# A change to a kernel

A Trainium2 kernel in raw Bass. Each change is traced through the code before it is run; then its result is given, and at the end why.

## The inputs

From the reference program:

~~~python
kernel_name = 'mk_perceiver_d1_seqx_r8_ad33a9'
~~~

The reference program's inputs, by name, type and shape:

~~~text
x: float32 [128, 32, 128]
ctx_1024: float32 [128, 257, 128]
L0_xattn_Wq: float32 [128, 128]
L0_xattn_bq: float32 [128]
L0_xattn_Wk: float32 [128, 128]
L0_xattn_bk: float32 [128]
L0_xattn_Wv: float32 [128, 128]
L0_xattn_bv: float32 [128]
L0_xattn_Wo: float32 [128, 128]
L0_xattn_bo: float32 [128]
L0_attn_ln1_g: float32 [128]
L0_attn_ln1_b: float32 [128]
L0_attn_ln2_g: float32 [128]
L0_attn_ln2_b: float32 [128]
L0_attn_tm_mix_k: float32 [128]
L0_attn_tm_mix_v: float32 [128]
L0_attn_tm_mix_r: float32 [128]
L0_attn_tm_Wk: float32 [128, 128]
L0_attn_tm_Wv: float32 [128, 128]
L0_attn_tm_Wr: float32 [128, 128]
L0_attn_time_decay: float32 [128]
L0_attn_time_first: float32 [128]
L0_attn_Wo: float32 [128, 128]
L0_attn_cm_mix_k: float32 [128]
L0_attn_cm_mix_r: float32 [128]
L0_attn_cm_Wk: float32 [128, 512]
L0_attn_cm_Wv: float32 [512, 128]
L0_attn_cm_Wr: float32 [128, 128]
L0_ffn_clip_x: float32 [1]
L0_ffn_clip_down: float32 [1]
L0_ffn_w_gate: float32 [352, 128]
L0_ffn_w_up: float32 [352, 128]
L0_ffn_w_down: float32 [128, 352]
~~~

## The kernel

This version passes the check below. Parts that the changes do not touch are left out, as marked.

~~~python
from contextlib import ExitStack
import concourse.bass as bass
from concourse import mybir
ALU = mybir.AluOpType
ACT = mybir.ActivationFunctionType
F32 = mybir.dt.float32
BF16 = mybir.dt.bfloat16
AX_X = mybir.AxisListType.X
RABSMAX = bass.bass_isa.ReduceOp.max
P = 128
B, S, D = 128, 32, 128
N_CTX = 257
HEADS, HD = 16, 8
CHUNK_B = 16
CHUNKS = B // CHUNK_B
TOK = CHUNK_B * S
TILES = TOK // P
PAIRS = CHUNK_B // 2
I_FFN = 352
I_TILES = [(0, 128), (128, 128), (256, 96)]
# ... lines 21 to 28 left out
W_PARTS = (WQ, WO, W_COLS)
# ... lines 30 to 32 left out
def perceiver_kernel(nc, x, ctx, weights, columns, biases, out):
    x_v = x.rearrange("(c q) s d -> c (q s) d", c=CHUNKS).rearrange("c (j p) d -> c p j d", p=P)
    out_v = out.rearrange("(c q) s d -> c (q s) d", c=CHUNKS).rearrange("c (j p) d -> c p j d", p=P)
    with ExitStack() as stack:
# ... lines 37 to 41 left out
        def sem(name):
            if name not in semaphores:
                semaphores[name] = stack.enter_context(nc.semaphore(name))
            return semaphores[name]
# ... lines 46 to 51 left out
        def carve(phase, shape, dt=F32):
# ... lines 53 to 56 left out
            at = taken[phase]
            taken[phase] += words
            assert taken[phase] <= 64 * 256, (phase, taken[phase])
            flat = arena[:, at:at + words]
# ... lines 61 to 72 left out
        ones_f = sb("ones_f", [P, P])
        ident_b = sb("ident_b", [P, P], BF16)
# ... lines 75 to 103 left out
        down_diag = sb("down_diag", [P, D])
# ... lines 105 to 116 left out
        GU = 2 * 3 * P
# ... lines 118 to 120 left out
        gu_int = k_flat[:, I_FFN:I_FFN + GU // 2].bitcast(BF16)
        down_int = k_flat[:, I_FFN + GU // 2:I_FFN + GU // 2 + I_FFN // 2].bitcast(BF16)
# ... lines 123 to 148 left out
        v_w = mix_buf(TOK)
# ... lines 150 to 166 left out
        h2_diff = sb("h2_diff", [P, CHUNK_B, S])
        mixed2 = sb("mixed2", [P, 2, CHUNK_B, S])
        e_cr = mix_buf(TOK)
        ln_cr = mix_buf(TOK)
        kc_relu = sb("kc_relu", [P, 4, TOK])
        kc = kc_relu
# ... lines 173 to 190 left out
        p_CT, p_K0, p_K1, p_G, p_S, p_0, p_1, p_2 = (
            bank(n) for n in ("p_CT", "p_K0", "p_K1", "p_G", "p_S", "p_0", "p_1", "p_2"))
        p_K = [p_K0, p_K1]
        ZQ_BANK, GATE_BANK, UP_BANK = [p_CT, p_S], [p_K0, p_K1, p_G], [p_0, p_1, p_2]
# ... lines 195 to 207 left out
        def _(sp):
            def load_weights(n):
                first = (0,) + W_PARTS
                sp.dma_start(W[:, first[n]:first[n + 1]], weights[:, first[n]:first[n + 1]]).then_inc(
# ... lines 212 to 274 left out
        def _(pe):
            mm = nc.tensor.matmul
            def bias_mm(psum, which):
                mm(psum[:, :], ones3[:, :], spread(bias_rows[:, which:which + 1, :], 1, 4), start=True, stop=False,
# ... lines 279 to 283 left out
            def ctx_T(c, p):
# ... lines 285 to 287 left out
                transposes(p_CT, lambda j: CTX[:, p % 4, j // 2, j % 2, :], ident).then_inc(sem("CT_ps"), 1)
            def project_K(c, p):
# ... lines 290 to 293 left out
                for j in range(4):
                    last = mm(p_K[p % 2][:, j * P:(j + 1) * P], CT[:, p % 2, j, :], w(WK), start=False,
                              stop=True, skip_group_check=True)
                last.then_inc(sem("K_ps"), 1)
            def make_G(c, p):
# ... lines 299 to 303 left out
                for b in range(2):
                    o = p_G[:, b * P:(b + 1) * P]
                    mm(o, CTX[:, p % 4, b, 0, :], K[:, p % 2, b, 0, :], start=True, stop=False)
                    mm(o, CTX[:, p % 4, b, 1, :], K[:, p % 2, b, 1, :], start=False, stop=False)
                    last = mm(o, left_rows[:, 0, 2 * p + b, :], left_rows[:, 1, 2 * p + b, :], start=False, stop=True)
                last.then_inc(sem("G_ps"), 1)
            def make_scores(c, p):
# ... lines 311 to 314 left out
                for kind in range(2):
                    for b in range(2):
                        at = 256 + kind * CHUNK_B + 2 * p + b
                        mm(p_S[:, at:at + 1], K_fold[:, p % 2, kind, b, :], ones_f[:, 0:1], start=True, stop=True)
                for b in range(2):
                    last = mm(p_S[:, b * P:(b + 1) * P], G[:, p % 2, b, :], w(WV), start=True, stop=True)
# ... lines 321 to 325 left out
            def make_q(c):
                pe.wait_ge(sem("xnT"), c + 1)
                wait(pe, "kc_relu", 4 * c - 8)
                bias_mm(p_0, BQ)
                for j in range(4):
                    last = mm(p_0[:, j * P:(j + 1) * P], xnT[:, j * P:(j + 1) * P], w(WQ), start=False, stop=True,
# ... lines 332 to 337 left out
            def attend(k):
# ... lines 339 to 341 left out
                mm(p_1[:, :], bv_mask[:, :], qks[:, :], start=True, stop=False, skip_group_check=True)
                for b in range(CHUNK_B):
                    last = mm(p_1[:, b * S:(b + 1) * S], scores[:, b, :], qk[:, b * S:(b + 1) * S], start=False,
                              stop=True, skip_group_check=True)
                last.then_inc(sem("oT_ps"), 1)
            def make_y(k):
                pe.wait_ge(sem("oT"), k + 1)
                wait(pe, "kc_relu", 4 * k - 5)
                bias_mm(p_2, BO)
                for j in range(4):
                    last = mm(p_2[:, j * P:(j + 1) * P], oT[:, j * P:(j + 1) * P], w(WO), start=False, stop=True,
                              skip_group_check=True)
                last.then_inc(sem("y_ps"), 1)
            def make_z1T(k, with_q):
                pe.wait_ge(sem("z1"), k + 1)
                if with_q:
                    pe.wait_ge(sem("q"), k + 2)
                transposes(p_0, lambda j: z1[:, j, :], ident).then_inc(sem("z1T_ps"), 1)
            def make_kvr(m, with_qT):
                pe.wait_ge(sem("mixed"), m + 1)
                for n, (psum, wt) in enumerate(((p_1, TMK), (p_2, TMV), (p_0, TMR))):
                    if n == 0:
                        wait(pe, "h2", m)
                    if n == 1:
                        wait(pe, "xB", m)
                    if n == 2 and with_qT:
                        pe.wait_ge(sem("qT"), m + 2)
                    mm(psum[:, :], w(wt), mixed[:, n].rearrange("p b t -> p (b t)"), start=True,
                       stop=True).then_inc(sem("kvr_ps"), 1)
            def make_y2(m, with_k):
                pe.wait_ge(sem("rw"), m + 1)
                if with_k:
                    pe.wait_ge(sem("x1"), m + 2)
                for j in range(4):
                    last = mm(p_2[:, j * P:(j + 1) * P], rw[:, j * P:(j + 1) * P], w(TMO), start=True, stop=True)
                last.then_inc(sem("y2_ps"), 1)
            def make_z2T(m):
                pe.wait_ge(sem("z2"), m + 1)
                wait(pe, "cm_out", m)
                transposes(p_1, lambda j: z2[:, j, :], ident).then_inc(sem("z2T_ps"), 1)
            def make_cr(n, with_m):
                pe.wait_ge(sem("mixed2"), n + 1)
                if with_m:
                    pe.wait_ge(sem("k_w"), n + 2)
                mr = mixed2[:, 1].rearrange("p b t -> p (b t)")
                for j in range(4):
                    last = mm(p_1[:, j * P:(j + 1) * P], mr[:, j * P:(j + 1) * P], w(CMR), start=True, stop=True)
                last.then_inc(sem("cr_ps"), 1)
            def make_ck(n, g, with_m):
                if g == 0 and with_m:
                    pe.wait_ge(sem("v_w"), n + 2)
                elif g == 1 and with_m:
                    pe.wait_ge(sem("e_r"), n + 2)
                elif g >= 2:
                    pe.wait_ge(sem("kc_relu"), 4 * n + g - 1)
                mm(CK_BANK[g][:, :], w(CMK + g * P), mixed2[:, 0].rearrange("p b t -> p (b t)"),
                   start=True, stop=True).then_inc(sem("ck_ps"), 1)
            def make_cv(n, with_q):
                pe.wait_ge(sem("kc"), 4 * n + 4)
                if with_q:
                    pe.wait_ge(sem("xnT"), n + 4)
                for j in range(4):
                    for g in range(4):
# ... lines 405 to 410 stand in the diff
                    if keys:
                        project_K(c, s)
                        if s < PAIRS - 1:
                            ctx_T(c, s + 1)
                        elif more:
                            ctx_T(c + 1, 0)
                        if s >= 1:
                            make_G(c, s - 1)
                    if s == 0 and tail:
                        make_G(k, PAIRS - 1)
                    if keys and s >= 2:
                        make_scores(c, s - 2)
                    if s < 2 and tail:
# ... lines 424 to 443 stand in the diff
                    if s == 2 and third:
                        make_ck(n, 1, second)
                    if s == 2 and first:
                        attend(k)
                    if s == 3 and third:
                        make_ck(n, 3, second)
                    if s == 3 and keys:
# ... lines 451 to 458 stand in the diff
            nc.tensor.transpose(p_0[:, 0:P], left_in[:, :], ident).then_inc(sem("setup_ps"), 1)
            ctx_T(0, 0)
            pe.wait_ge(sem("bias_rows"), 16)
            pe.wait_ge(sem("left_T"), 1)
            mm(p_1[:, 0:D], ones3[:, :], bias_rows[:, BK, :], start=True, stop=False)
            mm(p_1[:, 0:D], left_T[:, :], w(WK), start=False, stop=True).then_inc(sem("setup_ps"), 1)
            pe.wait_ge(sem("left_K"), 1)
            nc.tensor.transpose(p_2[:, 0:P], left_K[:, :], ident).then_inc(sem("setup_ps"), 1)
            pe.wait_ge(sem("bv_diag"), 1)
            mm(p_0[:, 0:P], ones_f[:, :], bv_mask[:, :], start=True, stop=True).then_inc(sem("setup_ps"), 1)
            pe.wait_ge(sem("left_KT"), 1)
            pe.wait_ge(sem("bv_mask"), 1)
            pe.wait_ge(sem("weights_in1"), 16)
            step(0, first=False, second=False, third=False, tail=False)
            step(1, second=False, third=False)
            step(2, third=False)
            with pe.Fori(3, CHUNKS - 1) as c:
                step(c)
# ... lines 477 to 490 stand in the diff
                pe.wait_ge(sem("zq"), c + 1)
                wait(pe, "zqT", c - 1)
                for j in range(4):
                    last = nc.tensor.transpose(ZQ_BANK[c % 2][:, :].bitcast(BF16)[:, j * P:(j + 1) * P],
                                               zq_v[:, c, j * P:(j + 1) * P], ident_b[:, :])
                last.then_inc(sem("zqT_ps"), 1)
            make_zqT(0)
            for c in range(CHUNKS):
                if c + 1 < CHUNKS:
                    make_zqT(c + 1)
                pe.wait_ge(sem("zqT"), c + 1)
                for g, (i0, m) in enumerate(I_TILES):
                    n = 3 * c + g
                    wait(pe, "hidden", n - 2)
                    mm(GATE_BANK[n % 3][0:m, :], gate_T[:, i0:i0 + m], zqT_v[:, c, :], start=True, stop=True)
                    mm(UP_BANK[n % 3][0:m, :], up_T[:, i0:i0 + m], zqT_v[:, c, :], start=True,
                       stop=True).then_inc(sem("gu_ps"), 1)
            down_bank = [p_G, p_2]
            for c in range(CHUNKS):
                pe.wait_ge(sem("hq"), 3 * c + 3)
                wait(pe, "down_read", c - 1)
                for j in range(4):
                    for g, (i0, m) in enumerate(I_TILES):
                        last = mm(down_bank[c % 2][:, j * P:(j + 1) * P], hq[0:m, c % 2, g, j * P:(j + 1) * P],
                                  down_T[0:m, g, :], start=(g == 0), stop=(g == 2))
                last.then_inc(sem("down_ps"), 1)
        @block.scalar
        def _(act):
            A = nc.scalar.activation
            def copy(dst, src):
                return A(dst, src, ACT.Copy)
            def copy_CT(c, p):
                i = PAIRS * c + p
                act.wait_ge(sem("CT_ps"), i + 1)
                wait(act, "K_ps", i - 1)
                copy(CT[:, p % 2].rearrange("p j s -> p (j s)"), p_CT[:, :]).then_inc(sem("CT_sb"), 1)
# ... lines 527 to 537 left out
            def copy_G(c, p):
# ... lines 539 to 541 left out
                copy(G[:, p % 2].rearrange("p b d -> p (b d)"), p_G[:, 0:2 * P]).then_inc(sem("G_sb"), 1)
# ... lines 543 to 573 left out
                copy(v_w[:, :], p_2[:, :]).then_inc(sem("v_w"), 1)
                act.wait_ge(sem("kvr_ps"), 3 * k + 3)
                A(e_r[:, :], p_0[:, :], ACT.Exp, scale=-1.0).then_inc(sem("e_r"), 1)
            def exp_decays(m):
# ... lines 578 to 583 left out
                A(ln_r[:, :], e_r[:, :], ACT.Ln, bias=ones_f[:, 0:1]).then_inc(sem("ln_r"), 1)
# ... lines 585 to 596 left out
            def relu_ck(m, g):
                act.wait_ge(sem("ck_ps"), 4 * m + g + 1)
                if g == 0:
                    wait(act, "cv_ps", m)
                A(kc_relu[:, g], CK_BANK[g][:, :], ACT.Relu).then_inc(sem("kc_relu"), 1)
            def sigmoid_cr(m):
                act.wait_ge(sem("e_cr_cap"), m + 1)
                A(ln_cr[:, :], e_cr[:, :], ACT.Ln, bias=ones_f[:, 0:1]).then_inc(sem("ln_cr"), 1)
# ... lines 605 to 612 left out
            def step(c, keys=True, first=True, second=True, third=True, tail=True, more=True):
                k, m, n = c - 1, c - 2, c - 3
                for s in range(PAIRS):
                    if keys:
                        exp_K(c, s)
                        if s < PAIRS - 1:
                            copy_CT(c, s + 1)
                        elif more:
                            copy_CT(c + 1, 0)
                        if s >= 1:
                            square_K(c, s - 1)
                            copy_G(c, s - 1)
                    if s == 0 and tail:
                        square_K(k, PAIRS - 1)
                        copy_G(k, PAIRS - 1)
                    if s == 0 and tail:
                        copy_qT(k)
                    if s == 0 and third:
                        scale_h2(n)
                    if s == 1 and first:
                        root_k(k)
                    if s == 1 and second:
                        copy_kvr(m)
                    if s == 2 and second:
                        exp_decays(m)
                    if s == 3 and first:
                        copy_oT(k)
                    if s == 4 and second:
                        ln_denominator(m)
                    if s == 4 and third:
                        sigmoid_cr(n)
                    if s == 5 and second:
                        exp_gate(m)
                    if s == 5 and first:
                        keep_x1(k)
                    if s == 7 and first:
                        scale_h1(k)
# ... lines 650 to 657 stand in the diff
                        relu_ck(n, 3)
                    if s == 3 and keys:
                        copy_xnT(c)
                    if s == 4 and keys:
                        exp_q(c)
                    if s == 6 and third:
                        keep_x2(n)
            nc.scalar.preload_act_table_set("natural_log_exp_and_others")
            act.wait_ge(sem("setup_ps"), 1)
            copy(left_T[:, :], p_0[:, 0:P]).then_inc(sem("left_T"), 1)
            copy_CT(0, 0)
            act.wait_ge(sem("columns_in"), 16)
            A(w_decay[:, :], col(C_DECAY), ACT.Exp).then_inc(sem("decay_exp"), 1)
            A(g_scale[:, 0:2], COL[:, C_CLIPX:C_CLIPD + 1], ACT.Exp, scale=-1.0).then_inc(sem("clip_exp"), 1)
            act.wait_ge(sem("setup_ps"), 2)
            A(left_e[:, :], p_1[:, 0:D], ACT.Exp).then_inc(sem("left_exp"), 1)
            act.wait_ge(sem("consts"), 1)
            step(0, first=False, second=False, third=False, tail=False)
            step(1, second=False, third=False)
            step(2, third=False)
            with act.Fori(3, CHUNKS - 1) as c:
                step(c)
            step(CHUNKS - 1, more=False)
            step(CHUNKS, keys=False)
            step(CHUNKS + 1, keys=False, first=False, tail=False)
            step(CHUNKS + 2, keys=False, first=False, second=False, tail=False)
            act.wait_ge(sem("gu_scale"), 1)
            def round_tokens(c):
                A(Z3[:, c, :], Z3[:, c, :], ACT.Identity, bias=round_col[:, :], scale=g_scale[:, 7:8]).then_inc(
                    sem("z_round"), 1)
            def copy_zqT(c):
                act.wait_ge(sem("zqT_ps"), c + 1)
                copy(zqT_v[:, c, :], ZQ_BANK[c % 2][:, :].bitcast(BF16)[:, 0:TOK]).then_inc(sem("zqT"), 1)
            for c in range(3):
                round_tokens(c)
            copy_zqT(0)
            for c in range(CHUNKS):
                for g, (i0, m) in enumerate(I_TILES):
# ... lines 696 to 705 left out
            for n in range(3 * CHUNKS):
                g, c = n % 3, n // 3
                m = I_TILES[g][1]
# ... lines 709 to 712 left out
        def _(ve_):
# ... lines 714 to 731 left out
            def copy_scores(c, p):
# ... lines 733 to 736 left out
                if p == PAIRS - 1:
                    v.tensor_copy(col_sums[:, :, :].rearrange("p k b -> p (k b)"),
                                  p_S[:, 256:256 + 2 * CHUNK_B]).then_inc(sem("col_sums"), 1)
                TT(scores[:, 2 * p:2 * p + 2, :], p_S[:, 0:2 * P].rearrange("p (b e) -> p b e", b=2),
                   spread(w(HEADMASK).rearrange("p (o e) -> p o e", o=1), 1, 2), ALU.mult).then_inc(sem("scores"), 1)
# ... lines 742 to 751 left out
            def centre_scale(n, src, scale, dst, done):
                for j in range(TILES):
                    last = TS(dst(j), src(j), mv[:, n, j, 0:1], scale[:, j:j + 1], ALU.subtract, ALU.mult)
# ... lines 755 to 768 left out
            def norm_q(c):
                ve_.wait_ge(sem("q_inv"), 2 * c + 2)
                TT(q_n[:, :].rearrange("p (h e) -> p h e", e=HD), q[:, :].rearrange("p (h e) -> p h e", e=HD),
                   spread(q_ss[:, 0, :].rearrange("p (h o) -> p h o", o=1), 2, HD), ALU.mult).then_inc(sem("q_n"), 1)
# ... lines 773 to 779 left out
            def scale_q(k):
                ve_.wait_ge(sem("k_norm"), 2 * k + 2)
                ve_.wait_ge(sem("k_ss"), k + 1)
                TT(k_sumn[:, :], k_norm[:, :], col_sums[:, 0, :], ALU.mult).then_inc(sem("k_sumn"), 1)
                ve_.wait_ge(sem("qT"), k + 1)
                TT(seq(qk[:, :]), seq(qT[:, :]), per_seq(k_norm[:, :]), ALU.mult)
                ve_.wait_ge(sem("k_sumn"), k + 1)
                TT(seq(qks[:, :]), seq(qT[:, :]), per_seq(k_sumn[:, :]), ALU.mult).then_inc(sem("qks"), 1)
# ... lines 788 to 800 left out
            def mix(h, diff, columns_, dst, done):
                for n, m in enumerate(columns_):
                    last = STT(dst[:, n], diff[:, :, :], col(m), h[:, :, 0:S], ALU.mult, ALU.add)
# ... lines 804 to 807 left out
            def scan_max(m):
# ... lines 809 to 817 left out
                TS(EX[:, 3], s_w[:, :], 0.0, -1.0, ALU.max, ALU.mult).then_inc(sem("ex_in23"), 1)
                ve_.wait_ge(sem("e_r"), m + 1)
                TS(e_r[:, :], e_r[:, :], LN_BOUND, None, ALU.min).then_inc(sem("e_r_cap"), 1)
            def scan_sums(m):
                ve_.wait_ge(sem("ex01"), m + 1)
                v.memset(seq(EX[:, 0])[:, :, 0:1], 0.0).then_inc(sem("e1b"), 1)
                ve_.wait_ge(sem("ex23"), m + 1)
                v.memset(seq(EX[:, 2])[:, :, 0:1], 1.0)
                v.memset(seq(EX[:, 3])[:, :, 0:1], 0.0).then_inc(sem("e12"), 1)
                ve_.wait_ge(sem("e1b"), m + 1)
                v.tensor_tensor_scan(BB[:, 1:TOK + 1], EX[:, 0], EX[:, 1], 0.0, ALU.mult, ALU.add).then_inc(sem("bb"), 1)
                ve_.wait_ge(sem("bb"), m + 1)
                ve_.wait_ge(sem("e12"), m + 1)
                TT(den[:, :], EX[:, 3], BB[:, 0:TOK], ALU.mult).then_inc(sem("den1"), 1)
                ve_.wait_ge(sem("den1"), m + 1)
                TT(den[:, :], den[:, :], EX[:, 2], ALU.add).then_inc(sem("den"), 1)
            def scan_values(m):
                ve_.wait_ge(sem("ev"), m + 1)
                v.tensor_tensor_scan(AA[:, 1:TOK + 1], EX[:, 0], ev[:, :], 0.0, ALU.mult, ALU.add).then_inc(sem("aa"), 1)
                ve_.wait_ge(sem("aa"), m + 1)
                TT(num1[:, :], EX[:, 3], AA[:, 0:TOK], ALU.mult).then_inc(sem("num1"), 1)
                ve_.wait_ge(sem("num1"), m + 1)
                ve_.wait_ge(sem("num2"), m + 1)
                TT(num[:, :], num1[:, :], num2[:, :], ALU.add).then_inc(sem("num"), 1)
            def make_rw(m):
                ve_.wait_ge(sem("num"), m + 1)
                ve_.wait_ge(sem("gate_inv"), m + 1)
                TT(rw[:, :], num[:, :], ln_r[:, :], ALU.mult).then_inc(sem("rw"), 1)
            def make_xB(m):
                ve_.wait_ge(sem("y2_ps"), m + 1)
                ve_.wait_ge(sem("h_in"), m + 1)
                TT(xB[:, :, :].rearrange("p j d -> p (j d)"), p_2[:, :], h_in[:, :, :].rearrange("p j d -> p (j d)"),
                   ALU.add).then_inc(sem("xB"), 1)
                ve_.wait_ge(sem("xB"), m + 1)
                layer_stats(2, lambda j: xB[:, j, :], m)
            def make_z2(m):
                ve_.wait_ge(sem("rs2"), 2 * m + 2)
                centre_scale(2, lambda j: xB[:, j, :], rs[:, 2, :], lambda j: z2[:, j, :], "z2")
            def mix_h2(m):
                ve_.wait_ge(sem("h2_diff"), m + 1)
                mix(h2, h2_diff, (C_CMK, C_CMR), mixed2, "mixed2")
# ... lines 859 to 864 stand in the diff
                wait(ve_, "x2_kept", m)
                TT(cm_out[:, :], p_1[:, :], e_cr[:, :], ALU.mult).then_inc(sem("cm_out"), 1)
                ve_.wait_ge(sem("cm_out"), m + 1)
                ve_.wait_ge(sem("x1B"), m + 1)
                TT(x2[:, :], cm_out[:, :], X2[:, m, :], ALU.add).then_inc(sem("x2"), 1)
                ve_.wait_ge(sem("x2"), m + 1)
                layer_stats(3, lambda j: x2[:, j * P:(j + 1) * P], m)
            def make_z3(m):
                ve_.wait_ge(sem("rs3"), 2 * m + 2)
                centre_scale(3, lambda j: x2[:, j * P:(j + 1) * P], rs[:, 3, :],
                             lambda j: Z3[:, m, j * P:(j + 1) * P], "z3")
                ve_.wait_ge(sem("z3"), m + 1)
                v.tensor_reduce(z_max[:, bass.ds(m, 1)], Z3[:, m, :], AX_X, ALU.max,
                                apply_absolute_value=True).then_inc(sem("z_max"), 1)
            def step(c, keys=True, first=True, second=True, third=True, tail=True, more=True):
                k, m, n = c - 1, c - 2, c - 3
                for s in range(PAIRS):
                    if keys:
                        make_K(c, s)
                        if s == 3:
                            copy_scores(c, 0)
                        if s >= 3:
                            copy_scores(c, s - 2)
                    if s < 2 and tail:
                        copy_scores(k, PAIRS - 2 + s)
                    if s == 1 and first:
                        sum_k(k)
                    if s == 0 and second:
                        mix_h1(m)
                    if s == 0 and keys:
                        normalise_x(c)
                    if s == 1 and third:
                        mix_h2(n)
                    if s == 1 and second:
                        scan_max(m)
                    if s == 2 and first:
# ... lines 901 to 906 stand in the diff
                        scan_sums(m)
                    if s == 4 and second:
                        scan_values(m)
                    if s == 4 and first:
                        make_x1(k)
                    if s == 5 and second:
# ... lines 913 to 921 stand in the diff
                    if s == 6 and keys:
                        sum_q(c)
                    if s == 7 and second:
                        make_z2(m)
                    if s == 7 and keys:
                        norm_q(c)
                    if s == 7 and third:
                        make_z3(n)
            v.memset(ones_f[:, :], 1.0)
            v.memset(ones3[:, :], 1.0)
            v.memset(half_pow[:, :], -0.5)
            v.memset(eps_layer, EPS_LAYER)
            v.memset(eps_rwkv, EPS_RWKV).then_inc(sem("consts"), 1)
            ve_.wait_ge(sem("biases_in"), 16)
            rest = bias_in
            for part in range(3):
                link(v.tensor_copy(bias_parts[:, part], rest[:, :, :]))
                if part < 2:
                    link(TT(bias_left[:, :, :], rest[:, :, :], bias_parts[:, part, :, :], ALU.subtract))
                    rest = bias_left
            v.memset(all_ones, 1.0).then_inc(sem("bias_parts"), 1)
            v.memset(PP[:, 0:1], FAR)
            v.memset(AA[:, 0:1], 0.0)
            v.memset(BB[:, 0:1], 0.0)
            v.memset(h1[:, :, 0:1], 0.0)
            v.memset(h2[:, :, 0:1], 0.0)
            v.memset(round_col[:, :], ROUND)
            v.memset(h_max[:, :], 0.0)
            ve_.wait_ge(sem("columns_in"), 16)
            ve_.wait_ge(sem("weights_in0"), 16)
            TS(bv_mask[:, :], ident, col(C_BV), None, ALU.mult)
            v.tensor_copy(ident_b[:, :], ident)
            ve_.wait_ge(sem("left_in"), 16)
            ve_.wait_ge(sem("left_exp"), 1)
            link(TS(left_e, left_e, 1.0, -1.0, ALU.min, ALU.add))
# ... lines 957 to 972 left out
            TT(left_KT2[:, :], left_KT[:, :], left_KT[:, :], ALU.mult).then_inc(sem("left_KT"), 1)
            ve_.wait_ge(sem("weights_in1"), 16)
            ve_.wait_ge(sem("setup_ps"), 4)
            TT(bv_mask[:, :], p_0[:, 0:P], w(HEADMASK), ALU.mult).then_inc(sem("bv_mask"), 1)
            ve_.wait_ge(sem("decay_exp"), 1)
            link(TS(w_decay[:, :], w_decay[:, :], -1.0, None, ALU.mult))
            link(TS(decay_row[:, :, :], seq(all_ones), w_decay[:, 0:1], None, ALU.mult))
            link(v.memset(decay_row[:, :, 0:1], FAR))
            def weight_integers():
                gu = w(GATE, GU).rearrange("p (g d) -> p g d", d=P)
                ve_.wait_ge(sem("weights_in2"), 16)
                v.tensor_reduce(w_max[:, 0:6], gu, AX_X, ALU.max, apply_absolute_value=True)
                link(v.tensor_reduce(w_max[:, 6:7], w(DOWN, I_FFN), AX_X, ALU.max, apply_absolute_value=True))
                link(TS(w_scale[:, 0:7], w_max[:, 0:7], 1.0 / QMAX, None, ALU.mult))
                link(v.reciprocal(w_inv[:, 0:7], w_scale[:, 0:7]))
                for g in range(6):
                    m = I_TILES[g % 3][1]
                    TS(gu_whole[0:m, g * P:(g + 1) * P], gu[0:m, g, :], w_inv[0:m, g:g + 1], ROUND, ALU.mult, ALU.add)
                link(TS(down_whole, w(DOWN, I_FFN), w_inv[:, 6:7], ROUND, ALU.mult, ALU.add))
                for g in range(6):
                    m = I_TILES[g % 3][1]
                    TS(gu_int[0:m, g * P:(g + 1) * P], gu_whole[0:m, g * P:(g + 1) * P], ROUND, None, ALU.subtract)
                TS(down_diag[:, :], ident, w_scale[:, 6:7], None, ALU.mult)
                TS(down_int, down_whole, ROUND, None, ALU.subtract).then_inc(sem("weight_ints"), 1)
            def keep_weight_integers():
                ve_.wait_ge(sem("wT_ps"), 1)
                v.tensor_copy(gate_T[:, 0:I_FFN], p_CT[:, :].bitcast(BF16)[:, 0:I_FFN])
                v.tensor_copy(up_T[:, 0:I_FFN], p_G[:, :].bitcast(BF16)[:, 0:I_FFN])
                for g, (_, m) in enumerate(I_TILES):
                    v.tensor_copy(down_T[0:m, g, :], p_S[:, :].bitcast(BF16)[0:m, g * P:(g + 1) * P])
                v.tensor_copy(down_scale[:, :], p_K0[:, 0:P]).then_inc(sem("down_scale"), 1)
            step(0, first=False, second=False, third=False, tail=False)
            step(1, second=False, third=False)
            step(2, third=False)
            with ve_.Fori(3, CHUNKS - 1) as c:
# ... lines 1008 to 1016 stand in the diff
            v.tensor_reduce(g_scale[:, 4:5], z_max[:, :], AX_X, ALU.max).then_inc(sem("z_max_row"), 1)
            link(TS(g_scale[:, 2:4], g_scale[:, 0:2], 1.0, None, ALU.add))
            link(v.reciprocal(g_scale[:, 2:4], g_scale[:, 2:4]))
            ve_.wait_ge(sem("z_max_all"), 1)
            link(TS(g_scale[:, 6:7], g_scale[:, 5:6], g_scale[:, 2:3], 1.0 / QMAX, ALU.mult, ALU.mult))
            link(v.reciprocal(g_scale[:, 7:8], g_scale[:, 6:7]))
            for g, (_, m) in enumerate(I_TILES):
                TS(gu_scale[0:m, g, 0:1], w_scale[0:m, g:g + 1], g_scale[0:m, 6:7], None, ALU.mult)
                last = TS(gu_scale[0:m, g, 1:2], w_scale[0:m, 3 + g:4 + g], g_scale[0:m, 6:7], None, ALU.mult)
            last.then_inc(sem("gu_scale"), 1)
            def clamp_tokens(c):
                ve_.wait_ge(sem("z_round"), c + 1)
                TS(zq_v[:, c, :], Z3[:, c, :], ROUND, QMAX, ALU.subtract, ALU.min).then_inc(sem("zq_low"), 1)
                ve_.wait_ge(sem("zq_low"), c + 1)
                TS(zq_v[:, c, :], zq_v[:, c, :], -QMAX - 1.0, None, ALU.max).then_inc(sem("zq"), 1)
            clamp_tokens(0)
            clamp_tokens(1)
            def max_hidden(n):
                g, c = n % 3, n // 3
                m = I_TILES[g][1]
                ve_.wait_ge(sem("hidden"), n + 1)
                v.tensor_reduce(h_max[0:m, n:n + 1], hidden[0:m, g, c, :], AX_X, ALU.max,
                                apply_absolute_value=True).then_inc(sem("h_max"), 1)
            for c in range(CHUNKS):
                for g, (_, m) in enumerate(I_TILES):
                    n = 3 * c + g
                    ve_.wait_ge(sem("silu"), n + 1)
                    STT(hidden[0:m, g, c, :], UP_BANK[n % 3][0:m, :], gu_scale[0:m, g, 1:2], silu[n % 3][0:m, :],
                        ALU.mult, ALU.mult).then_inc(sem("hidden"), 1)
                    if n >= 1:
                        max_hidden(n - 1)
                    if g == 1 and c + 2 < CHUNKS:
                        clamp_tokens(c + 2)
            max_hidden(3 * CHUNKS - 1)
            ve_.wait_ge(sem("h_max"), 3 * CHUNKS)
            v.tensor_reduce(g_scale[:, 8:9], h_max[:, :], AX_X, ALU.max).then_inc(sem("h_max_row"), 1)
            ve_.wait_ge(sem("h_max_all"), 1)
            link(TS(g_scale[:, 12:13], g_scale[:, 9:10], g_scale[:, 3:4], 1.0 / QMAX, ALU.mult, ALU.mult))
            v.reciprocal(g_scale[:, 13:14], g_scale[:, 12:13]).then_inc(sem("h_inv"), 1)
            link(TS(down_scale[:, :], down_scale[:, :], g_scale[:, 12:13], None, ALU.mult))
            def scale_output(c):
                ve_.wait_ge(sem("down_ps"), c + 1)
                TT(Z3[:, c, :].rearrange("p (j d) -> p j d", j=TILES),
                   [p_G, p_2][c % 2][:, :].rearrange("p (j d) -> p j d", j=TILES),
                   spread(down_scale[:, :].rearrange("p (o d) -> p o d", o=1), 1, TILES), ALU.mult).then_inc(sem("down_read"), 1)
            def clamp_hidden(n):
                g, c = n % 3, n // 3
                m = I_TILES[g][1]
# ... lines 1065 to 1067 left out
            for n in range(3 * CHUNKS):
                m = I_TILES[n % 3][1]
# ... lines 1070 to 1081 left out
        def _(pool):
# ... lines 1083 to 1091 left out
            def inv_std(n, eps, c, done, at):
                pool.wait_ge(sem(f"mv{n}"), 2 * c + 2)
                TT(ve[:, n, :], mv[:, n, :, 1], eps, ALU.add).then_inc(sem(done), 1)
                pool.wait_ge(sem(done), at + 1)
                TT(rs[:, n, :], ve[:, n, :], half_pow[:, 0:TILES], ALU.pow).then_inc(sem(done), 1)
            def square_q(c):
                pool.wait_ge(sem("q"), c + 1)
                TT(q_sq[:, :], q[:, :], q[:, :], ALU.mult).then_inc(sem("q_sq"), 1)
            def roots_x1(k):
                inv_std(1, eps_layer, k, "rs1_step", 6 * k)
                pool.wait_ge(sem("rs1_step"), 6 * k + 2)
                TT(r_tmp[:, 0, :], rs[:, 1, :], rs[:, 1, :], ALU.mult).then_inc(sem("rs1_step"), 1)
                pool.wait_ge(sem("rs1_step"), 6 * k + 3)
                TT(r_tmp[:, 1, :], r_tmp[:, 0, :], mv[:, 1, :, 1], ALU.mult).then_inc(sem("rs1_step"), 1)
# ... lines 1106 to 1110 left out
                TT(r12[:, :], r_tmp[:, 0, :], rs[:, 1, :], ALU.mult).then_inc(sem("rs1"), 1)
# ... lines 1112 to 1116 left out
                TT(EX[:, 1], k_w[:, :], PP[:, 1:TOK + 1], ALU.subtract).then_inc(sem("ex_in1"), 1)
            def weigh_values(m):
                pool.wait_ge(sem("ex01"), m + 1)
                pool.wait_ge(sem("v_w"), m + 1)
                TT(ev[:, :], EX[:, 1], v_w[:, :], ALU.mult).then_inc(sem("ev"), 1)
                pool.wait_ge(sem("e12"), m + 1)
                TT(num2[:, :], EX[:, 2], v_w[:, :], ALU.mult).then_inc(sem("num2"), 1)
            def add_logs(m):
                pool.wait_ge(sem("ln_den"), m + 1)
                pool.wait_ge(sem("ln_r"), m + 1)
                TT(ln_den[:, :], ln_den[:, :], ln_r[:, :], ALU.add).then_inc(sem("ln_sum"), 1)
            def add_x1B(m):
                pool.wait_ge(sem("xB"), m + 1)
                pool.wait_ge(sem("x1_kept"), m + 1)
                TT(X2[:, m, :], X2[:, m, :], xB[:, :, :].rearrange("p j d -> p (j d)"), ALU.add).then_inc(sem("x1B"), 1)
            def diff_h2(m):
                pool.wait_ge(sem("h2"), m + 1)
                TT(h2_diff[:, :, :], h2[:, :, 1:S + 1], h2[:, :, 0:S], ALU.subtract).then_inc(sem("h2_diff"), 1)
            def square_ck(m, g):
                pool.wait_ge(sem("kc_relu"), 4 * m + g + 1)
                TT(kc[:, g], kc_relu[:, g], kc_relu[:, g], ALU.mult).then_inc(sem("kc"), 1)
            def step(c, keys=True, first=True, second=True, third=True, tail=True, more=True):
                k, m, n = c - 1, c - 2, c - 3
                for s in range(PAIRS):
                    if keys and s >= 1:
                        fold_K(c, s - 1)
                    if s == 0 and tail:
                        fold_K(k, PAIRS - 1)
                    if s == 0 and third:
                        diff_h2(n)
                    if s == 0 and keys:
                        inv_std(0, eps_layer, c, "rs0", 2 * c)
                    if s == 1 and second:
                        exponent_k(m)
                    if s == 3 and second:
# ... lines 1152 to 1158 stand in the diff
                        roots_x1(k)
                    if s == 5 and keys:
                        square_q(c)
                    if s == 6 and third:
                        inv_std(3, eps_layer, n, "rs3", 2 * n)
                    if s == 6 and second:
                        inv_std(2, eps_rwkv, m, "rs2", 2 * m)
                    if s == 7 and first:
                        diff_h1(k)
                    if s == 7 and second:
                        add_x1B(m)
            pool.wait_ge(sem("consts"), 1)
            step(0, first=False, second=False, third=False, tail=False)
            step(1, second=False, third=False)
            step(2, third=False)
            with pool.Fori(3, CHUNKS - 1) as c:
                step(c)
            step(CHUNKS - 1, more=False)
            step(CHUNKS, keys=False)
            step(CHUNKS + 1, keys=False, first=False, tail=False)
            step(CHUNKS + 2, keys=False, first=False, second=False, tail=False)
            pool.wait_ge(sem("z_max_row"), 1)
            g_.partition_all_reduce(g_scale[:, 5:6], g_scale[:, 4:5], P, RABSMAX).then_inc(sem("z_max_all"), 1)
            pool.wait_ge(sem("h_max_row"), 1)
            g_.partition_all_reduce(g_scale[:, 9:10], g_scale[:, 8:9], P, RABSMAX).then_inc(sem("h_max_all"), 1)
            for c in range(CHUNKS - 1):
                pool.wait_ge(sem("down_read"), c + 1)
                TT(Z3[:, c, :], Z3[:, c, :], X2[:, c, :], ALU.add).then_inc(sem("result"), 1)
_ORDER = ["x", "ctx", "weights", "columns", "biases"]
def kernel(**inputs):
    import numpy as np
    import concourse.bacc as bacc
    from concourse.bass_utils import run_bass_kernel_spmd as run
    a = {k: np.ascontiguousarray(v) for k, v in inputs.items()}
    att, ffn = (lambda n: a["L0_attn_" + n]), (lambda n: a["L0_ffn_" + n])
# ... lines 1194 to 1217 left out
~~~

## The check

Each version is built for the chip and then run in the instruction-level simulator with its race detector on. The run must end, and the outputs must be finite and agree with the reference within bounds. A version can fail by a data race, a semaphore race, a deadlock, NaN or inf, wrong values, a read of memory that it has not written, or a refusal by the build. The simulator fills memory that was never written with NaN and refuses most reads of bytes that still belong to an earlier tile. The race detector takes semaphore waits and drains, with what follows from them, as order. Queue order serves between TensorE's matmuls and transposes, except in the row-tile case below; on another engine it does not order a compute instruction's write after an earlier compute instruction's read, whatever the distance. It also counts as data races, when nothing orders them, two engines on one PSUM bank and 32-partition quadrant, reads included; two matmuls from different row tiles of one tiling mode into one bank and quadrant; and two Pool instructions in which different Q7 cores both read or both write the same 16 partitions, the cores being counted from each operand's start partition. A wait on an engine's compute instruction covers its earlier compute instructions. Most reads of SBUF or PSUM bytes last written under another tensor's name are refused, padding included.

## Change 1, to the kernel above

~~~diff
--- before.py
+++ after.py
@@ -405,6 +405,15 @@
                         last = mm(p_1[:, j * P:(j + 1) * P], kc[:, g, j * P:(j + 1) * P], w(CMV + g * P),
                                   start=(g == 0), stop=(g == 3))
                 last.then_inc(sem("cv_ps"), 1)
+            def transpose_weights():
+                pe.wait_ge(sem("weight_ints"), 1)
+                for d, at in ((p_CT[:, :].bitcast(BF16), 0), (p_G[:, :].bitcast(BF16), 3 * P)):
+                    for g, (i0, m) in enumerate(I_TILES):
+                        nc.tensor.transpose(d[:, i0:i0 + m], gu_int[0:m, at + g * P:at + (g + 1) * P], ident_b[0:m, 0:m])
+                for g, (i0, m) in enumerate(I_TILES):
+                    nc.tensor.transpose(p_S[:, :].bitcast(BF16)[0:m, g * P:(g + 1) * P], down_int[:, i0:i0 + m],
+                                        ident_b[:, :])
+                mm(p_K0[:, 0:P], ones_f[:, :], down_diag[:, :], start=True, stop=True).then_inc(sem("wT_ps"), 1)
             def step(c, keys=True, first=True, second=True, third=True, tail=True, more=True):
                 k, m, n = c - 1, c - 2, c - 3
                 for s in range(PAIRS):
@@ -424,20 +433,26 @@
                         make_scores(k, PAIRS - 2 + s)
                     if s == 0 and tail:
                         make_qT(k)
+                    if s == 0 and third:
+                        make_z2T(n)
                     if s == 1 and second:
                         if isinstance(c, int) and c == 2:
                             pe.wait_ge(sem("weights_in2"), 16)
                         make_kvr(m, first)
                     if s == 2 and third:
+                        make_ck(n, 0, second)
                         make_cr(n, second)
-                        make_ck(n, 0, second)
                     if s == 3 and third:
                         make_ck(n, 2, second)
                     if s == 4 and first:
                         make_y(k)
+                    if s == 5 and second and not keys:
+                        make_y2(m, first)
                     if s == 5 and third:
+                        if not second:
+                            transpose_weights()
                         make_cv(n, keys)
-                    if s == 6 and second:
+                    if s == 6 and second and keys:
                         make_y2(m, first)
                     if s == 7 and first:
                         make_z1T(k, keys)
@@ -451,8 +466,6 @@
                         make_xnT(c)
                     if s == 4 and keys:
                         make_q(c)
-                    if s == 7 and second:
-                        make_z2T(m)
             pe.wait_ge(sem("weights_in0"), 16)
             pe.wait_ge(sem("consts"), 1)
             pe.wait_ge(sem("left_in"), 16)
@@ -477,14 +490,6 @@
             step(CHUNKS - 1, more=False)
             step(CHUNKS, keys=False)
             step(CHUNKS + 1, keys=False, first=False, tail=False)
-            pe.wait_ge(sem("weight_ints"), 1)
-            for d, at in ((p_CT[:, :].bitcast(BF16), 0), (p_G[:, :].bitcast(BF16), 3 * P)):
-                for g, (i0, m) in enumerate(I_TILES):
-                    nc.tensor.transpose(d[:, i0:i0 + m], gu_int[0:m, at + g * P:at + (g + 1) * P], ident_b[0:m, 0:m])
-            for g, (i0, m) in enumerate(I_TILES):
-                nc.tensor.transpose(p_S[:, :].bitcast(BF16)[0:m, g * P:(g + 1) * P], down_int[:, i0:i0 + m],
-                                    ident_b[:, :])
-            mm(p_K0[:, 0:P], ones_f[:, :], down_diag[:, :], start=True, stop=True).then_inc(sem("wT_ps"), 1)
             step(CHUNKS + 2, keys=False, first=False, second=False, tail=False)
             pe.wait_ge(sem("down_scale"), 1)
             def make_zqT(c):
@@ -650,8 +655,8 @@
                     if s == 7 and keys:
                         root_q(c)
                     if s == 2 and third:
+                        relu_ck(n, 0)
                         exp_cr(n)
-                        relu_ck(n, 0)
                         relu_ck(n, 1)
                     if s == 3 and third:
                         relu_ck(n, 2)
@@ -859,6 +864,10 @@
             def cap_cr(m):
                 ve_.wait_ge(sem("e_cr"), m + 1)
                 TS(e_cr[:, :], e_cr[:, :], LN_BOUND, None, ALU.min).then_inc(sem("e_cr_cap"), 1)
+            def square_parts(m, parts):
+                for g in parts:
+                    ve_.wait_ge(sem("kc_relu"), 4 * m + g + 1)
+                    TT(kc[:, g], kc_relu[:, g], kc_relu[:, g], ALU.mult).then_inc(sem("kc"), 1)
             def make_x2(m):
                 ve_.wait_ge(sem("cv_ps"), m + 1)
                 ve_.wait_ge(sem("rc"), m + 1)
@@ -901,6 +910,10 @@
                         scale_q(k)
                     if s == 2 and keys:
                         make_xn(c)
+                    if s == 2 and third and not keys:
+                        square_parts(n, (0, 1))
+                    if s == 3 and third and not keys:
+                        square_parts(n, (2, 3))
                     if s == 3 and third:
                         cap_cr(n)
                     if s == 3 and second:
@@ -913,9 +926,15 @@
                         make_rw(m)
                     if s == 5 and keys:
                         make_q(c)
+                    if s == 5 and not keys and second:
+                        make_xB(m)
                     if s == 5 and third:
+                        if not keys and second and not first:
+                            weight_integers()
+                        if not second:
+                            keep_weight_integers()
                         make_x2(n)
-                    if s == 6 and second:
+                    if s == 6 and keys and second:
                         make_xB(m)
                     if s == 6 and first:
                         make_z1(k)
@@ -1008,9 +1027,7 @@
                 step(c)
             step(CHUNKS - 1, more=False)
             step(CHUNKS, keys=False)
-            weight_integers()
             step(CHUNKS + 1, keys=False, first=False, tail=False)
-            keep_weight_integers()
             step(CHUNKS + 2, keys=False, first=False, second=False, tail=False)
             ve_.wait_ge(sem("z_max"), CHUNKS)
             ve_.wait_ge(sem("clip_exp"), 1)
@@ -1152,7 +1169,7 @@
                         weigh_values(m)
                     if s == 4 and second:
                         add_logs(m)
-                    if s == 4 and third:
+                    if s == 4 and third and keys:
                         for g in range(4):
                             square_ck(n, g)
                     if s == 5 and first:
~~~

### Trace

1. Hunks in order.
 - PE: `transpose_weights()` becomes a function (p_CT, p_G, p_S, p_K0; `weight_ints`, `wT_ps`).
 - PE step: `make_z2T` moves from s 7 with m to s 0 of the next step with n (p_1). `make_ck(n, 0, second)` moves ahead of `make_cr`. `make_y2` moves to s 5, before `make_cv`, when keys are off (p_2). `transpose_weights` moves to s 5 of the last step.
 - PE tail: the inline transposes leave.
 - ACT: `relu_ck(n, 0)` goes before `exp_cr(n)`.
 - DVE: a new `square_parts` (`kc_relu`, `kc`) runs at s 2 and 3 with keys off. `make_xB` runs at s 5 with keys off. `weight_integers` and `keep_weight_integers` run inside s 5.
 - Pool: `square_ck` runs only with keys on.

2. Trip counts. CHUNKS = 8. Steps are 0, 1, 2, the loop 3..6, 7, 8 (keys off), 9 (first and tail off), and 10 (only third on). `third` covers n = 0..7 in steps 3..10. `make_z2T` formerly ran with m = 0..7 in steps 2..9 and now runs with n = 0..7 in steps 3..10, so the count holds at eight.

3. Does moving `make_z2T` break p_1? It waits `z2` n+1, which DVE raises at s 7 of the step before, and `cm_out` n, which is the read of `cv` n-1. The next p_1 writer with second on is `make_kvr` part 0, which waits `h2` at m = n+1, the reader of this transpose. DVE overwrites z2 at s 7 only after `make_xB` waited `y2_ps` m+1. That increment is later on PE than this transpose, and a wait on it covers the earlier transpose. ACT `scale_h2(n)` at s 0 follows `copy_qT(k)`, and PE issues `make_qT(k)` before `make_z2T(n)`, so no cycle forms. This place closes.

4. Who protects the mixed2 read in `make_ck` g = 0? The code reads
 `if g == 0 and with_m: pe.wait_ge(sem("v_w"), n + 2)`
 and then `mm(CK_BANK[g][:, :], w(CMK + g * P), mixed2[:, 0]...)`.
 There is no `mixed2` wait. The only one is the first line of `make_cr`, `pe.wait_ge(sem("mixed2"), n + 1)`. In the old order `make_cr` came first and covered every ck. In the new order ck 0 is issued ahead of it.

5. Could `v_w` n+2 imply `mixed2` n+1 in a middle trip, c = 4, n = 1, m = 2? `v_w` comes from ACT after kvr(2), which needs `mixed` from `mix_h1(m)`, placed by DVE at s 0. kvr also needs `h2` >= 2. `mix_h2(1)` is at DVE s 1, after `sum_k(k)`, and depends on Pool's `h2_diff`. The printed parts of that chain (`mixed`, `h2`, `kvr_ps`) all precede `mix_h2`. Parts of `copy_kvr`, `project_K`, `make_G` and `make_scores` are left out, so these trips are not decided on printed lines alone.

6. The last trip removes that doubt. Step 10 has keys, first, second and tail off, n = 7. PE executes:
 - s 0: `make_z2T(7)`, waiting `z2` >= 8 and `cm_out` >= 7.
 - s 1: nothing, as `make_kvr` needs second and the scores need tail.
 - s 2: `make_ck(7, 0, False)`. `with_m` is False and g is 0, so no wait at all.
 The matmul reads mixed2[:, 0] straight after the z2T transposes.

7. When is mixed2 for n = 7 written? ACT `scale_h2(7)` follows `z2T_ps` and raises `h2`. Pool `diff_h2(7)` waits `h2` >= 8 and raises `h2_diff`. DVE `mix_h2(7)` waits `h2_diff` >= 8 and writes `dst[:, n]`, which is mixed2[:, 0] and then mixed2[:, 1]. Three engines sit between the transpose and the write, and PE waits on none of them before the ck 0 read. Does an earlier wait order the write? `z2` >= 8 comes from DVE step 9, s 7, before `mix_h2(7)`. In the other direction, `mix_h2(7)` waits only on things caused by `z2T_ps`, which is incremented before ck 0 is issued, so the write is not ordered after the read either. The pair is unordered both ways.

8. Effect: ck 0 would read the n = 6 mixture, or bytes being replaced, and the last chunk would get wrong values as well. The race is met at or before that point.

9. `relu_ck(n, 0)` before `exp_cr(n)`: ck_ps 4n+1 now arrives before `cr_ps`, so PE and ACT orders match. `wait(act, "cv_ps", m)` stays for the in-place kc. No cycle.

10. `kc` has two incrementing engines. Pool gives n = 0..4, reaching 20; DVE takes n = 5..7, reaching 32. DVE's first increment waits `kc_relu` >= 21, from ck(5, 0), issued after cv(4), which waited `kc` >= 20. The increments are ordered. The operands are SBUF fp32, legal for DVE.

11. `make_y2` before `make_cv` in step 9, with_k False: is p_2 free? `ck_ps` for g = 2 is consumed by `relu_ck(6, 2)`; the g = 0 wait on v_w, the g = 1 wait on e_r and the g >= 2 wait on the relu two parts earlier point to alternating p_2 and p_0, though the CK_BANK line is left out. PE waits `rw` >= 8. DVE reaches `make_rw` only after `square_parts(6, (2, 3))` waited `kc_relu` >= 28. That covers the bank.

12. `transpose_weights` in step 10 waits `weight_ints`, raised by DVE in step 9 s 5, and `keep_weight_integers` waits `wT_ps` before DVE's `make_x2(7)`. PE raises `wT_ps` ahead of `make_cv(7)`. No cycle. The aliasing of `gu_whole` is left out.

13. Weighing. The unguarded mixed2[:, 0] read exists on every schedule in step 10 and possibly from step 3 on, where mixed2 would be unwritten if PE came first. That NaN or stale read depends on timing; the missing order does not. Every PE wait in step 10 up to this read is printed. The forecast is a data race on mixed2 between DVE's write and PE's ck 0 matmul.

Verdict before the run: it fails with a data race (chance of passing: 3 in 100).

### Result

The version failed with a data race.

~~~text
RaceCondition: Single-core race (core 0)
READ(mixed2) without proper synchronization with prior op WRITE(mixed2) which is DVE instruction #255, but this READ is only synchronized with DVE instructions through #254.
Prior Instruction I-3881 : DVE TensorScalarPtr wait:S[h2_diff]>=R[DVE_tmp_3878] out=[dt.float32@mixed2_set:[[1024, 128], [1, 512]]] in=[dt.float32@h2_diff_set:[[512, 128], [1, 512]], dt.float32@COL_set+10:[[14, 128], [1, 1]], dt.float32@h2_set:[[528, 128], [33, 16], [1, 32]]] op0=AluOpType.mult reverse0=False op1=AluOpType.add reverse1=False apply_transpose=False is_tensor_scalar_addr=False is_scalar_tensor_tensor=True is_tensor_tensor_scan=False negate_second_output=False 
Current Instruction I-1294 :  PE Matmult wait:S[v_w]>=R[PE_tmp_1174] out=[dt.float32@p_2_set:[[512, 128], [1, 512]]] in=[dt.float32@mixed2_set:[[1024, 128], [1, 512]], dt.float32@W_set+1408:[[3552, 128], [1, 128]]] start_tensor_calc=True stop_tensor_calc=True tile_size=(128, 128) tile_position=(0, 0)  update:S[ck_ps]++1
~~~

## Trying a fix

Step 4 found it: `make_ck` g = 0 precedes the `mixed2` wait. PE I-1294 is that matmul into p_2, synchronized through DVE #254; `mix_h2` write I-3881 is DVE #255. Its `v_w` wait means `with_m` is true, so step 5's doubt is settled too.

~~~diff
--- before.py
+++ after.py
@@ -389,4 +389,6 @@
                 last.then_inc(sem("cr_ps"), 1)
             def make_ck(n, g, with_m):
+                if g == 0:
+                    pe.wait_ge(sem("mixed2"), n + 1)
                 if g == 0 and with_m:
                     pe.wait_ge(sem("v_w"), n + 2)
~~~

The wait orders both mixed2 writes before ck 0, and later ck matmuls follow it on PE. In step 10 it also covers the p_2 and p_0 readers. `make_cr` already waited for this count at s 2, and DVE raises it at s 1 without needing ck 0, so no new cycle appears. The remaining risk is a second race from the moved `make_z2T`, `make_xB` or weight transposes, where left-out waits and arena aliases matter. Chance of passing: 84 in 100.

The patched version passed the check.

The run confirms the repaired order; no chip ran the patched version. The patch cures the fault and keeps the reorder. The overlap it takes away between ck 0 and the write of `mixed2[:, 0]` was the race itself; ck 0 now waits for the write of `mixed2[:, 1]` as well, which it does not read. The wait left in `make_cr` is now redundant: ck 0 waits for the same count just ahead of it. "It also covers the p_2 and p_0 readers" rests partly on the left-out CK_BANK line. The moved `make_z2T`, `make_xB` and weight transposes passed together, and none was tested alone.

## Why change 1 failed

A wait serves the instructions behind it in its own queue, so moving a call ahead of it takes that wait's protection away. Before the change, the first line of `make_cr` stood ahead of all four ck parts. The Trainium skill, in "Trainium Architecture — The Big Picture", says that the engines run in parallel and synchronize only through semaphores, and calls unsynchronised access a real hazard. A chip could multiply an old or half-replaced mixture (not run).

The trace in hindsight. The trace's forecast was right, and steps 4 and 6 decided it, with the part of step 7 that finds no PE wait on the write. A trip with `second` on already fails, before the last step.

Step 5 is false in "(`mixed`, `h2`, `kvr_ps`) all precede `mix_h2`": no printed line orders the PE increment `kvr_ps` before `mix_h2`. Step 7 is false in "which is incremented before ck 0 is issued": the increment fires when the last transpose completes, and ck 0 is only later in the queue. Neither changes the finding.

Step 11 guessed at the left-out CK_BANK line; the message shows the bank of the reported part alone, and the others remain inferred. Step 12 left the aliasing of `gu_whole` open; the patched version passed with it.

To carry over. When a call is moved ahead of another on one engine, list the waits inside the overtaken call and check which operands of the moved call relied on them, both on trips where its own conditional waits exist and on trips where they vanish.
